# A change to a kernel

A Trainium2 kernel in raw Bass. Each change is traced through the code before it is run; then its result is given, and at the end why.

## The inputs

From the reference program:

~~~python
kernel_name = 'mk_seq_preln_d1_jaxref_r4_29c9e0'
_drawn_inputs = setup_inputs
def setup_inputs(seed: int=0):
    np.random.seed(seed)
    _w = jnp.asarray
    def _L0_attn_setup():
        import jax, jax.numpy as jnp
        import numpy as np
        NUM_HEADS = 16
        def _l2_normalize_complex(z):
            n = jnp.sqrt(jnp.sum(jnp.abs(z) ** 2, axis=-1, keepdims=True))
            return z / n
        key = jax.random.key(seed)
        k1, k2, k3, k4 = jax.random.split(key, 4)
        B, S, D = (4, 1024, 512)
        scale = 1.0 / np.sqrt(D)
        return {'x': jax.random.normal(k1, (B, S, D), dtype=jnp.float32), 'W_q': jax.random.normal(k2, (D, D), dtype=jnp.float32) * scale, 'W_kv': jax.random.normal(k3, (D, D), dtype=jnp.float32) * scale, 'W_o': jax.random.normal(k4, (D, D), dtype=jnp.float32) * scale}
    _L0_attn_in = _L0_attn_setup()
    def _L0_ffn_setup():
        import jax, jax.numpy as jnp
        import numpy as np
        B, S, H, I = (1, 64, 512, 1536)
        def _quantized_matmul(x, w, scale):
            wq = w.astype(jnp.float8_e4m3fn).astype(x.dtype)
            y = jnp.einsum('bsi,io->bso', x, wq)
            return y * scale
        key = jax.random.key(seed)
        ks = jax.random.split(key, 7)
        return {'x': jax.random.normal(ks[0], (B, S, H), dtype=jnp.float32), 'gate_w': jax.random.normal(ks[1], (H, I), dtype=jnp.float32) * 0.02, 'up_w': jax.random.normal(ks[2], (H, I), dtype=jnp.float32) * 0.02, 'down_w': jax.random.normal(ks[3], (I, H), dtype=jnp.float32) * 0.02, 'gate_scale': jax.random.uniform(ks[4], (I,), dtype=jnp.float32, minval=0.5, maxval=1.5), 'up_scale': jax.random.uniform(ks[5], (I,), dtype=jnp.float32, minval=0.5, maxval=1.5), 'down_scale': jax.random.uniform(ks[6], (H,), dtype=jnp.float32, minval=0.5, maxval=1.5)}
    _L0_ffn_in = _L0_ffn_setup()
    _d = {'L0_attn_x': _L0_attn_in['x'], 'L0_attn_W_q': _L0_attn_in['W_q'], 'L0_attn_W_kv': _L0_attn_in['W_kv'], 'L0_attn_W_o': _L0_attn_in['W_o'], 'L0_ffn_gate_w': _L0_ffn_in['gate_w'], 'L0_ffn_up_w': _L0_ffn_in['up_w'], 'L0_ffn_down_w': _L0_ffn_in['down_w'], 'L0_ffn_gate_scale': _L0_ffn_in['gate_scale'], 'L0_ffn_up_scale': _L0_ffn_in['up_scale'], 'L0_ffn_down_scale': _L0_ffn_in['down_scale']}
    _x0 = _d['L0_attn_x']
    _d['L0_attn_x'] = jax.random.normal(jax.random.fold_in(jax.random.key(seed), 1), (4, 512, 512), dtype=_x0.dtype)
    del _x0
    return _d
def setup_inputs(seed=0):
    import zlib
    import numpy as np
    out = dict(_drawn_inputs(seed))
    spreads = {}
    factors = {}
    for name, (base, spread) in spreads.items():
        noise = np.random.default_rng([zlib.crc32(name.encode()), seed]).standard_normal(out[name].shape)
        drawn = base * np.exp(spread * noise) if base else spread * noise
        out[name] = jnp.asarray(drawn.astype(out[name].dtype))
    for name, factor in factors.items():
        out[name] = (out[name] * factor).astype(out[name].dtype)
    return out
~~~

## The kernel

This version passes the check below. Parts that the changes do not touch are left out, as marked.

~~~python
import numpy as np
import concourse.bass as bass
from concourse import mybir
from contextlib import ExitStack
F32 = mybir.dt.float32
F32R = mybir.dt.float32r
F16 = mybir.dt.float16
F8 = mybir.dt.float8e4
ALU = mybir.AluOpType
ACT = mybir.ActivationFunctionType
AX = mybir.AxisListType
P = 128
NB = 4
NT = 4
KT = 4
# ... lines 16 to 18 left out
HD = 32
EPS = 1e-5
def constants():
    n = np.arange(HD)[:, None]
    j = np.arange(16)[None, :]
    ang = 2.0 * np.pi * n * j / HD
    alt = np.where(n[:, 0] % 2 == 0, 1.0, -1.0)
    fre, fim = np.sqrt(2.0) * np.cos(ang), -np.sqrt(2.0) * np.sin(ang)
    fre[:, 0], fim[:, 0] = 1.0, alt
    ire, iim = np.cos(ang) / HD, -np.sin(ang) / HD
    ire[:, 0], iim[:, 0] = 1.0 / HD, alt / HD
    fwd = np.zeros((P, P))
    inv = np.zeros((P, P))
    for h in range(4):
# ... lines 33 to 45 stand in the diff
    order = [("heads", 0, g) for g in range(2)] + [("fold", 0, k) for k in range(KT)]
    order += [("qk", 0, 0, 0), ("qk", 0, 1, 0)] + [("heads", 1, g) for g in range(2)]
    order += [("fold", 1, k) for k in range(KT)]
    order += [("qk", 0, t, w) for t in range(NT) for w in range(2) if t > 1 or w > 0]
    order += [("size",)] + [("wo", j) for j in range(KT)] + [("tri", 0, 0), ("tri", 0, 1)]
    order += [("pT", 0, 0), ("tri", 0, 2), ("tri", 0, 3), ("pT", 0, 1), ("o", 0, 0), ("pT", 0, 2), ("o", 0, 1),
# ... lines 52 to 60 stand in the diff
        order += [("o", b, 3)]
    at, before, last = {}, {}, {}
    for n, piece in enumerate(order):
        at[piece] = n % 8 if n < first else n % 2
        before[piece] = last.get(at[piece])
        last[at[piece]] = piece
    leaves = {}
    for n, piece in enumerate(order[:first]):
        leaves[n % 8] = piece
    return at, before, leaves
def build(nc, x, w_q, w_kv, woT, gate_w, up_w, down_w, gs_d, us_d, ds_d, cst_d, cst2_d, id_d, out):
    ctx = ExitStack()
    with ctx:
        def sb(name, shape, dt):
            return ctx.enter_context(nc.sbuf_tensor(name, shape, dt))
        def sem(name):
            return ctx.enter_context(nc.semaphore(name))
        cst = sb("cst", [P, 384], F32)
        gu = sb("gu", [P, 3, 8, 512], F16)
# ... lines 80 to 87 stand in the diff
        ks = sb("ks", [P, 2, NT, 512], F16)
        tu = sb("tu", [P, 2, 512], F32)
        pT = sb("pT", [P, 2, 512], F32R)
        h = sb("h", [P, 3, NT, 512], F32)
        hT = sb("hT", [P, 2, 2, KT, 512], F16)
# ... lines 93 to 96 left out
        zT = sb("zT", [P, NT, 2, 512], F16)
# ... lines 98 to 101 left out
        ones = sb("ones", [P, P], F32)
        size = sb("size", [P, 8], F32)
        half = sb("half", [P, 4, 1024], F8)
        near = sb("near", [P, 2, 1024], F8)
        own = sb("own", [P, 6, 512], F32)
        bst = sb("bst", [P, 8, 6], F32)
        mv1 = sb("mv1", [P, NT, 2], F32)
# ... lines 109 to 112 left out
        E1 = sb("E1", [P, 3, NT], F32)
        sc = sb("sc", [P, NT, 32], F32)
# ... lines 115 to 120 stand in the diff
        cst2 = sl[:, :, :].rearrange("p a n -> p (a n)")[:, 0:384]
        inv = cst2[:, 0:128]
# ... lines 123 to 132 left out
        ba = [bank("ba0"), bank("ba1")] + [bg, bu] + bd
        s_fold, s_qk, s_tri, s_pT, s_o = (sem("pe_" + n) for n in ("fold", "qk", "tri", "pT", "o"))
        s_g, s_u, s_d, s_wohi, s_wolo = (sem("pe_" + n) for n in ("g", "u", "d", "wohi", "wolo"))
        a_wf, a_xh, a_sq, a_cp, a_ks, a_row = (sem("act_" + n) for n in ("wf", "xh", "sq", "cp", "ks", "row"))
        a_ws, a_rt0 = sem("act_ws"), sem("act_rt0")
        s_size, a_size, a_unit, v_size, v_inv, p_ones = (
            sem(n) for n in ("pe_size", "act_size", "act_unit", "dve_size", "dve_inv", "pool_ones"))
        a_pT, a_hT, a_silu, a_fu, a_wohi, a_wolo = (sem("act_" + n) for n in ("pT", "hT", "silu", "fu", "wohi", "wolo"))
        a_rt1, a_rt2, a_tr, a_minus, a_half = (sem("act_" + n) for n in ("rt1", "rt2", "tr", "minus", "half"))
        v_one, v_zero, v_ws, v_head, v_wf = (sem("dve_" + n) for n in ("one", "zero", "ws", "head", "wf"))
        v_r1, v_xn, v_xl, s_heads = sem("dve_r1"), sem("dve_xn"), sem("dve_xl"), sem("pe_heads")
        v_sum, v_mv1, v_n1, v_kn, v_qn, v_T, v_U = (sem("dve_" + n) for n in ("sum", "mv1", "n1", "kn", "qn", "T", "U"))
        v_pT, v_h, v_mv2, v_n2, v_hn, v_hT = (sem("dve_" + n) for n in ("pT", "h", "mv2", "n2", "hn", "hT"))
        v_half = sem("dve_half")
        v_f, v_fu, v_y, v_out, v_near, v_rd = (
            sem("dve_" + n) for n in ("f", "fu", "y", "out", "near", "rd"))
        p_xl, p_carry, p_ks, p_re, p_im, p_z, p_out = (
            sem("pool_" + n) for n in ("xl", "carry", "ks", "re", "im", "z", "out"))
        d_xT = [sem(f"d_xT{t}") for t in range(NT)]
        d_x = [[sem(f"d_x{s}{t}") for t in range(NT)] for s in range(3)]
        d_o = [[sem(f"d_o{s}{t}") for t in range(NT)] for s in range(3)]
        d_w = [sem(f"d_w{n}") for n in range(NPR)]
        d_raw = [[sem(f"d_raw{w}{f}") for f in range(KT)] for w in range(2)]
# ... lines 156 to 161 stand in the diff
            for w, src in ((0, gate_w), (1, up_w)):
                pairs.append((src[P * j:P * j + P, :],
# ... lines 164 to 166 left out
        AT, BEFORE, LEAVES = tenancies()
        places = {"n0": raw[0], "n1": stage, "x2": h[:, 2, :, :], "g1": raw[1], "g2": woR, "e": own}
        def stage_at(n):
            name, half = STAGE[n]
# ... lines 171 to 175 left out
        def part_at(buf, n):
            part = buf[:, n % (4 if buf is half else 2), :]
# ... lines 178 to 182 left out
        def rounded(n):
            return v_rd, n + 1
# ... lines 185 to 188 left out
        def emptied(piece):
            kind, *at = piece
            if kind == "size":
                return v_size, 1
            if kind == "heads":
                return v_head, 3 * (2 * at[0] + at[1]) + 1
            if kind == "fold":
                return v_wf, 4 * at[0] + at[1] + 1
            if kind == "wo":
# ... lines 198 to 203 stand in the diff
        def d_done(n, t):
            if n < NB * NI - 3:
                return 4 * n + t + 1
            return 4 * (NB * NI - 3) + LAST.index((t, n % NI)) + 1
        T_OWN = [False, True, False, True] + [True] * 12
        def pT_at(b, t):
            return zT[:, t, :, :] if b == 0 else z_parts(t)
# ... lines 211 to 223 left out
        def xs_free(e, b, t):
            if 4 * b + t > 1:
                was_b, was_t = divmod(4 * b + t - 2, NT)
                e.wait_ge(d_xT[was_t], 32 * (was_b + 1))
# ... lines 228 to 233 stand in the diff
        SUM = "vavavava"
        def summed(j):
            return (v_ws if SUM[j] == "v" else a_ws), SUM[:j + 1].count(SUM[j])
        def folded(w, k):
            return 7 * w + KT + k
        def raw_rows(j):
            return raw[j // KT][:, j % KT, :]
        def vacant(e, piece):
            if BEFORE[piece] is not None:
                e.wait_ge(*emptied(BEFORE[piece]))
# ... lines 244 to 247 left out
        def pe_heads(e, w, g):
# ... lines 249 to 254 left out
            e.matmul(ba[AT["heads", w, g]][:, 0:2], heads, wsum[:, j:j + 2], start=True, stop=True).then_inc(s_heads, 1)
        def pe_fold(e, w, f):
            j = KT * w + f
            e.wait_ge(v_head, 3 * (j // 2) + 2 + j % 2)
            for k in range(KT):
# ... lines 260 to 263 left out
                if k == KT - 1 or f == KT - 1:
                    m.then_inc(s_fold, 1)
        def pe_qk(e, b, t, w):
            i = AT["qk", b, t, w]
            vacant(e, ("qk", b, t, w))
            for k in range(KT):
                for part_x, part_w in ((0, 0), (0, 1), (1, 0)):
                    if k == 0 and part_x == part_w:
                        e.wait_ge(d_xT[t], 32 * (b + 1))
                    if b == 0 and t == 0 and part_x == part_w:
                        e.wait_ge(v_wf, 4 * w + k + 1)
# ... lines 275 to 280 stand in the diff
            vacant(e, ("tri", b, t))
            e.wait_ge(p_ks, 4 * b + t + 1)
            if b == 0 and t == 0:
                e.wait_ge(a_tr, 1)
            for s in tiles:
                for part in range(2):
                    c = e.matmul(ba[i][:, :], tr16[:, 0 if s == t else 1, :], ks[:, part, s, :],
                                 start=s == tiles[0] and part == 0, stop=s == t and part == 1)
            c.then_inc(s_tri, 1)
        def pe_pT(e, b, t):
            i = AT["pT", b, t]
            vacant(e, ("pT", b, t))
            e.wait_ge(p_z, 4 * b + t + 1)
# ... lines 294 to 298 left out
        def pe_o(e, b, t):
            i = AT["o", b, t]
            src = pT_at(b, t)
# ... lines 302 to 326 left out
        def pe_wo_low(e, j):
# ... lines 328 to 331 left out
            e.matmul(ba[i][:, :], minus[:, :], wo[:, 0, j, :], start=False, stop=True,
                     skip_group_check=True).then_inc(s_wolo, 1)
# ... lines 334 to 380 left out
        def tensor_program(e):
# ... lines 382 to 461 left out
            pe_o(e, 1, 3)
            pe_down(e, 9)
# ... lines 464 to 470 stand in the diff
                    pe_qk(e, nxt, 1, 1)
# ... lines 472 to 480 stand in the diff
                pe_gate_up(e, b, 2)
                if nxt < NB:
# ... lines 483 to 516 left out
        def act_sum_w(e, j):
            e.wait_ge(d_raw[j // KT][j % KT], 16)
            e.activation(tu[:, j // 2 % 2, :], raw_rows(j), ACT.Abs, accum_out=wsum[:, j:j + 1]).then_inc(a_ws, 1)
        def act_root0(e, b, ts):
            piece = roots_of(b, ts[0])
            e.wait_ge(v_r1, 2 * piece + 1)
            e.activation(E1[:, 1, ts[0]:ts[-1] + 1], E1[:, 0, ts[0]:ts[-1] + 1], ACT.Sqrt).then_inc(a_rt0, 1)
        def act_xh(e, b, t):
            e.wait_ge(v_xn, 4 * b + t + 1)
            xs_free(e, b, t)
            e.activation(xs[:, t % 2, 0, :], xn[:, t % 2, :], ACT.Copy).then_inc(a_xh, 1)
        def act_wf(e, w, k):
            e.wait_ge(s_fold, folded(w, k))
            e.activation(wf[:, w, 0, k, :], ba[AT["fold", w, k]][:, :], ACT.Copy).then_inc(a_wf, 1)
        def act_qk(e, b, t, w):
            n = number(b, t, w)
            i = AT["qk", b, t, w]
            e.wait_ge(s_qk, n + 1)
            if n > 1:
                e.wait_ge(v_sum, n - 1)
            if b > 0 and t == 0:
                e.wait_ge(p_z, 4 * b)
            e.activation(tu[:, n % 2, :], ba[i][:, :], ACT.Square).then_inc(a_sq, 1)
            if b > 0:
                if w == 0 and b == 1:
                    e.wait_ge(s_pT, t + 1)
                elif w == 0:
                    e.wait_ge(s_o, 4 * (b - 1) + t + 1)
# ... lines 545 to 550 stand in the diff
            e.activation(Q[:, g, :], S[:, g, :], ACT.Sqrt).then_inc(a_rt1, 1)
        def act_sqrt2(e, b, ts):
# ... lines 553 to 556 left out
        def act_ks(e, b, t):
# ... lines 558 to 565 left out
            if b > 0:
                for part in range(2):
                    e.wait_ge(d_hT[part], 64 * b)
            e.activation(ks[:, 0, t, :], qk[:, t, 1, :], ACT.Copy).then_inc(a_ks, 1)
        def act_row(e, b, t):
# ... lines 571 to 573 left out
            e.activation(qk[96:128, t, 1, :], ba[AT["tri", b, t]][96:128, :], ACT.Copy).then_inc(a_row, 1)
            e.wait_ge(a_row, 3 * (b - 1) + t + 1)
            e.dma_start(qk[0:1, t, 1, :], qk[127:128, t, 1, :]).then_inc(d_carry, 16)
        def act_pT(e, t):
            e.wait_ge(s_pT, t + 1)
            e.activation(pT_at(0, t)[:, 0, :], ba[AT["pT", 0, t]][:, :], ACT.Copy).then_inc(a_pT, 1)
# ... lines 580 to 635 left out
        def scalar_program(e):
# ... lines 637 to 763 left out
            act_xh(e, 2, 1)
            act_fu(e, 10)
            act_xh(e, 2, 2)
# ... lines 767 to 770 left out
            act_hT(e, 1, 2)
            act_hT(e, 1, 3)
# ... lines 773 to 800 stand in the diff
                if nxt < NB:
                    act_ks(e, nxt, 1)
# ... lines 803 to 816 left out
                act_silu(e, b * NI + 6)
                if nxt < NB:
# ... lines 819 to 824 stand in the diff
                if nxt < NB:
                    act_hT(e, nxt, 0)
# ... lines 827 to 832 left out
                    act_hT(e, nxt, 2)
                    act_hT(e, nxt, 3)
# ... lines 835 to 850 stand in the diff
            e.tensor_reduce(wsum[:, j:j + 1], raw_rows(j), AX.X, ALU.add,
                            apply_absolute_value=True).then_inc(v_ws, 1)
        def dve_head(e, w, g):
            j = KT * w + 2 * g
            e.wait_ge(s_heads, 2 * w + g + 1)
            e.reciprocal(per_head[:, j:j + 2], ba[AT["heads", w, g]][:, 0:2]).then_inc(v_head, 1)
            e.wait_ge(v_head, 3 * (2 * w + g) + 1)
            for n in (j, j + 1):
                e.tensor_scalar(fs[:, n, :], fwd, per_head[:, n:n + 1], None, ALU.mult).then_inc(v_head, 1)
        def dve_zero(e):
            e.memset(ks[:, 0, 0, :], 0.0).then_inc(v_zero, 1)
        def dve_wf(e, w, k):
            e.wait_ge(a_wf, 4 * w + k + 1)
            e.tensor_tensor(wf[:, w, 1, k, :], ba[AT["fold", w, k]][:, :], wf[:, w, 0, k, :],
                            ALU.subtract).then_inc(v_wf, 1)
        def dve_round(e, n):
            e.wait_ge(d_w[n], 16)
            e.tensor_scalar(part_at(near, n), stage_at(n), 2.0, -2.0, ALU.min, ALU.max, saturate=False).then_inc(v_near, 1)
            e.wait_ge(*clamped(n))
            e.wait_ge(*halved(n))
            e.scalar_tensor_tensor(out=pairs[n][1], in0=part_at(half, n), scalar=1.0, in1=part_at(near, n),
                                   op0=ALU.max, op1=ALU.mult).then_inc(v_rd, 1)
        def dve_sum(e, b, t, w):
            n = number(b, t, w)
            v = tu[:, n % 2, :].rearrange("p (c j) -> p c j", c=NH)
            e.wait_ge(a_sq, n + 1)
            e.tensor_reduce(S[:, t, NH * w:NH * w + NH], v, AX.X, ALU.add).then_inc(v_sum, 1)
        def dve_stats1(e, b, t):
            e.wait_ge(*x_landed(b, t))
            e.bn_stats(bst[:, t, :], h[:, b % 3, t, :]).then_inc(v_mv1, 1)
            e.wait_ge(v_mv1, 2 * (4 * b + t) + 1)
            e.bn_aggr(mv1[:, t, :], bst[:, t, :]).then_inc(v_mv1, 1)
        def dve_root0_head(e, b, ts):
            g = slice(ts[0], ts[-1] + 1)
            e.wait_ge(v_mv1, 2 * (4 * b + ts[-1]) + 2)
            e.tensor_scalar(E1[:, 0, g], mv1[:, g, 1], EPS, None, ALU.add).then_inc(v_r1, 1)
        def dve_root0_tail(e, b, ts):
            g = slice(ts[0], ts[-1] + 1)
            piece = roots_of(b, ts[0])
            e.wait_ge(a_rt0, piece + 1)
            e.reciprocal(E1[:, 2, g], E1[:, 1, g]).then_inc(v_r1, 1)
        def dve_xn(e, b, t):
            e.wait_ge(v_r1, 2 * roots_of(b, t) + 2)
            if 4 * b + t > 1:
# ... lines 895 to 900 stand in the diff
        def dve_refine(e, sem_, at, e_ap, q_ap, y_ap, a_ap, out_ap):
            e.reciprocal(y_ap, q_ap).then_inc(sem_, 1)
            e.wait_ge(sem_, at + 1)
            e.scalar_tensor_tensor(out=a_ap, in0=y_ap, scalar=-0.5, in1=y_ap, op0=ALU.mult, op1=ALU.mult).then_inc(sem_, 1)
            e.wait_ge(sem_, at + 2)
            e.tensor_tensor(a_ap, a_ap, e_ap, ALU.mult).then_inc(sem_, 1)
            e.wait_ge(sem_, at + 3)
            e.scalar_tensor_tensor(out=out_ap, in0=a_ap, scalar=1.5, in1=y_ap, op0=ALU.add, op1=ALU.mult).then_inc(sem_, 1)
        def dve_norm_tail(e, b, ts):
            g = slice(ts[0], ts[-1] + 1)
            piece = n1_of(b, ts[0])
            e.wait_ge(a_rt1, piece + 1)
            dve_refine(e, v_n1, 4 * piece, S[:, g, :], Q[:, g, :], y0[:, g, :], Q[:, g, :], sc[:, g, :])
        def head_scale(t, w):
# ... lines 915 to 921 stand in the diff
            n = 4 * b + t
            bank_ = ba[AT["tri", b, t]]
            qn, own = qk[:, t, 0, :], T_OWN[n]
            buf = tu if own else ff
            T, U = buf[:, 0, :], buf[:, 1, :]
# ... lines 927 to 930 left out
            if b > 0:
                e.wait_ge(p_z, n)
            elif t > 1:
                e.wait_ge(p_z, t - 1)
            if own:
                e.wait_ge(v_sum, 8 * (b + 1))
            e.tensor_tensor(T, qn, bank_[:, :], ALU.mult).then_inc(v_T, 1)
            (q_re, q_im), (c_re, c_im) = split_parts(qn), split_parts(bank_[:, :])
            u_re, u_im = split_parts(U)
            e.tensor_tensor(u_re, q_re, c_im, ALU.mult).then_inc(v_T, 1)
            e.tensor_tensor(u_im, q_im, c_re, ALU.mult).then_inc(v_U, 1)
        def dve_pT(e, t):
            e.wait_ge(a_pT, t + 1)
            dst = pT_at(0, t)
            e.tensor_tensor(dst[:, 1, :], ba[AT["pT", 0, t]][:, :], dst[:, 0, :], ALU.subtract).then_inc(v_pT, 1)
        def dve_wo_size(e):
            e.wait_ge(s_size, 1)
            e.tensor_reduce(size[:, 4:5], ba[AT["size",]][:, 0:KT], AX.X, ALU.add).then_inc(v_size, 1)
# ... lines 949 to 1033 left out
        def vector_program(e):
# ... lines 1035 to 1207 left out
            dve_xn(e, 2, 3)
# ... lines 1209 to 1211 left out
            dve_fu(e, 11)
            dve_hT(e, 1, 2)
# ... lines 1214 to 1250 stand in the diff
                dve_fu(e, b * NI + 2)
                if nxt < NB:
                    dve_zl(e, nxt, 0)
                    dve_scale(e, nxt, 2, 1)
                dve_f(e, b * NI + 4)
                if nxt < NB:
                    dve_scale(e, nxt, 2, 0)
# ... lines 1258 to 1263 stand in the diff
                dve_f(e, b * NI + 5)
                if nxt < NB:
                    dve_o(e, nxt, 0)
                dve_fu(e, b * NI + 4)
                if nxt < NB:
                    dve_scale(e, nxt, 3, 0)
                dve_f(e, b * NI + 6)
                dve_fu(e, b * NI + 5)
# ... lines 1272 to 1279 stand in the diff
                    dve_o(e, nxt, 3)
                    dve_ln2_head(e, nxt, range(NT))
                dve_fu(e, b * NI + 6)
                if nxt < NB:
                    dve_ln2_tail(e, nxt, range(NT))
                    dve_hn(e, nxt, 0)
# ... lines 1286 to 1304 stand in the diff
                if nxt < NB:
# ... lines 1306 to 1325 stand in the diff
            dve_scale_out(e, NB - 1, 3)
            dve_out(e)
        def pool_ones(e):
            e.memset(ones[:, :], 1.0).then_inc(p_ones, 1)
        def pool_xl(e, b, t):
# ... lines 1331 to 1336 stand in the diff
                e.wait_ge(d_carry, 16 * (3 * (b - 1) + t))
                e.tensor_tensor(qk[0:1, t, 1, :], qk[0:1, t, 1, :], qk[0:1, t - 1, 1, :], ALU.add).then_inc(p_carry, 1)
            e.wait_ge(a_ks, 4 * b + t + 1)
            e.tensor_tensor(ks[:, 1, t, :], qk[:, t, 1, :], ks[:, 0, t, :], ALU.subtract).then_inc(p_ks, 1)
        def pool_product(e, b, t):
            n = 4 * b + t
            buf = tu if T_OWN[n] else ff
            qn = qk[:, t, 0, :]
# ... lines 1345 to 1347 left out
            e.tensor_tensor(q_re, t_re, t_im, ALU.subtract).then_inc(p_re, 1)
            e.tensor_tensor(q_im, u_re, u_im, ALU.add).then_inc(p_im, 1)
            e.wait_ge(p_re, n + 1)
            e.wait_ge(p_im, n + 1)
            e.tensor_copy(slot_0(qn), slot_0(buf[:, 0, :])).then_inc(p_z, 1)
        def pool_out(e, b, t):
            hh = h[:, b % 3, t, :]
            e.wait_ge(v_y, 4 * b + t + 1)
            e.tensor_tensor(hh, y_at(b, t), hh, ALU.add).then_inc(p_out, 1)
        def pool_out_half(e):
            hh = h[:, (NB - 1) % 3, 2, 256:512]
            e.wait_ge(v_y, 4 * (NB - 1) + 3)
            e.tensor_tensor(hh, sl[:, 0, 256:512], hh, ALU.add).then_inc(p_out, 1)
        def gpsimd_program(e):
# ... lines 1362 to 1389 left out
            for b in range(1, NB):
# ... lines 1391 to 1395 left out
                if nxt < NB:
# ... lines 1397 to 1400 left out
                    pool_product(e, nxt, 1)
                    pool_product(e, nxt, 2)
# ... lines 1403 to 1412 stand in the diff
        def sp_xT(e, b, t):
            if b > 1:
                e.wait_ge(s_qk, number(b - 2, t, 1) + 1)
            e.wait_ge(a_xh, 4 * b + t + 1)
            for part in range(2):
# ... lines 1418 to 1423 stand in the diff
                e.wait_ge(s_fold, folded(0, KT - 1))
                e.wait_ge(*rounded(1))
            elif b == 1:
                e.wait_ge(*rounded(14))
            else:
                e.wait_ge(s_u, NI * (b - 1))
            for part in range(2):
                e.dma_start(hT[:, b % 2, part, :, P * t:P * t + P], ks[:, part, t, :], transpose=True).then_inc(d_hT[part], 16)
# ... lines 1432 to 1436 left out
        def sp_x(e, b, t):
            if b == 2:
                e.wait_ge(*rounded(2 + t // 2))
# ... lines 1440 to 1442 left out
        def sp_weights(e, n):
            before = stage_before(n)
            if before is not None:
                e.wait_ge(*rounded(before))
            elif STAGE[n][0] == "n0":
                e.wait_ge(s_fold, folded(0, KT - 1))
# ... lines 1449 to 1473 left out
        def sync_program(e):
# ... lines 1475 to 1541 left out
            for b in range(1, NB):
# ... lines 1543 to 1553 left out
                if nxt < NB:
                    sp_zT(e, nxt, 0)
                    sp_zT(e, nxt, 1)
# ... lines 1557 to 1573 stand in the diff
                e.wait_ge(d_o[0][t], 16 * 2)
                e.wait_ge(d_o[1][t], 16)
# ... lines 1576 to 1624 left out
~~~

## The check

Each version is built for the chip and then run in the instruction-level simulator with its race detector on. The run must end, and the outputs must be finite and agree with the reference within bounds. A version can fail by a data race, a semaphore race, a deadlock, NaN or inf, wrong values, a read of memory that it has not written, or a refusal by the build. The simulator fills memory that was never written with NaN and refuses most reads of bytes that still belong to an earlier tile.

## Change 1, to the kernel above

~~~diff
--- before.py
+++ after.py
@@ -33,13 +33,17 @@
         r = slice(HD * h, HD * h + HD)
         fwd[r, r] = np.concatenate([fre, fim], 1)
         inv[r, r] = np.concatenate([ire, iim], 1)
-    heads = np.kron(np.eye(4), np.ones((HD, HD))) / 2.0 ** 14
+    heads = np.kron(np.eye(4), np.ones((HD, HD))) / 2.0 ** 13
     ident = np.eye(P)
     tri = np.triu(np.ones((P, P)))
     ones = np.ones((P, P))
     return (np.concatenate([fwd, heads, ident], 1).astype(np.float32),
             np.concatenate([inv, tri, ones], 1).astype(np.float32))
 NPR = 18
+SEVEN = (1, 6, 2, 7, 5, 4, 3)
+X_BLOCK = {1: 0, 2: 2, 4: 4, 5: 6, 6: 8, 7: 10, 3: 12}
+X_PIECE = {1: 0, 2: 0, 4: 1, 5: 1, 6: 1, 7: 2, 3: 2}
+X_COLS = ((0, 512), (512, 1280), (1280, 1792))
 STAGE = (("n0", 0), ("n0", 1), ("x2", 0), ("x2", 1), ("g1", 0), ("g1", 1), ("g2", 0), ("g2", 1), ("e", 0),
          ("e", 1), ("e", 2), ("n1", 0), ("n1", 1), ("n1", 0), ("n1", 1), ("e", 0), ("e", 1), ("e", 2))
 def tenancies():
@@ -52,9 +56,12 @@
               ("pT", 0, 3), ("o", 0, 2), ("o", 0, 3), ("qk", 1, 0, 0), ("qk", 1, 0, 1)]
     first = len(order)
     for b in range(1, NB):
-        if b > 1:
-            order += [("qk", b, 0, w) for w in range(2)]
-        order += [("qk", b, t, w) for t in (1, 2, 3) for w in range(2)]
+        if b == NB - 1:
+            order += [("seven", j, p) for j in range(2) for p in SEVEN]
+        else:
+            if b > 1:
+                order += [("qk", b, 0, w) for w in range(2)]
+            order += [("qk", b, t, w) for t in (1, 2, 3) for w in range(2)]
         order += [("tri", b, 0)]
         for t in range(NT):
             order += ([("o", b, t - 1)] if t else []) + ([("tri", b, t + 1)] if t < NT - 1 else [])
@@ -80,8 +87,7 @@
         dw = sb("dw", [P, NI, 512], F32R)
         wf = sb("wf", [P, 2, 2, KT, 512], F16)
         wo = sb("wo", [P, 2, KT, 512], F16)
-        xn = sb("xn", [P, 2, 512], F32)
-        xs = sb("xs", [P, 2, 2, 512], F16)
+        xw = sb("xw", [P, 4096], F16)
         xT = sb("xT", [P, 2, 2, KT, 512], F16)
         fs = sb("fs", [P, 8, P], F32)
         qk = sb("qk", [P, NT, 2, 512], F32)
@@ -115,6 +121,18 @@
         E2 = sb("E2", [P, 5, NT], F32)
         wsum = sb("wsum", [P, 8], F32)
         per_head = sb("per_head", [P, 8], F32)
+        xn = xw[:, 0:2048].bitcast(F32).rearrange("p (a n) -> p a n", a=2)
+        xs = xw[:, 2048:4096].rearrange("p (t a n) -> p t a n", t=2, a=2)
+        xs7 = xw[:, 0:3584].rearrange("p (a n) -> p a n", a=2)
+        xts = xT[:, :, :, :, :].rearrange("p b a k n -> p (b a k n)")[:, 0:7168].rearrange("p (a k n) -> p a k n", a=2, k=14)
+        whole = own[:, 4:6, :].rearrange("p a n -> p (a n)")
+        halves = half[:, :, :].rearrange("p a n -> p (a n)").bitcast(F32)
+        slots = [halves[:, 0:512], whole[:, 0:512], whole[:, 512:1024], halves[:, 512:1024]]
+        w_sum = {1: zT[:, 0:2, :, :], 2: zT[:, 2:4, :, :],
+                 3: own[:, 0:2, :].rearrange("p a n -> p (a n)").bitcast(F16).rearrange("p (a k n) -> p a k n", a=2, k=2),
+                 4: own[:, 2:4, :].rearrange("p a n -> p (a n)").bitcast(F16).rearrange("p (a k n) -> p a k n", a=2, k=2)}
+        p1 = fs[:, :, :].rearrange("p a n -> p (a n)").rearrange("p (a n) -> p a n", a=2)
+        u3 = near[:, :, :].rearrange("p a n -> p (a n)").bitcast(F32)
         fwd = cst[:, 0:128]
         heads = cst[:, 128:256]
         ident = cst[:, 256:384]
@@ -156,6 +174,10 @@
         d_hT = [sem("d_hT_high"), sem("d_hT_low")]
         d_zT = [sem(f"d_zT{t}") for t in range(NT)]
         a_zh, v_zl = sem("act_zh"), sem("dve_zl")
+        s_seven, a_p1, a_xh7, p_xl7, a_th, v_tl = (
+            sem(n) for n in ("pe_seven", "act_p1", "act_xh7", "pool_xl7", "act_th", "dve_tl"))
+        v_t, v_x7, v_s7, v_u2, v_u3, v_c = (sem("dve_" + n) for n in ("t", "x7", "s7", "u2", "u3", "c"))
+        d_x7 = [sem(f"d_x7{n}") for n in range(3)]
         d_cst, d_cst2, d_id, d_wo, d_sc, d_carry = (sem("d_" + n) for n in ("cst", "cst2", "id", "wo", "sc", "carry"))
         pairs = []
         for j in range(NI // 2):
@@ -198,6 +220,10 @@
                 return a_wolo, at[0] + 1
             if kind == "qk":
                 return a_cp, number(*at) + 1
+            if kind == "seven":
+                j, p = at
+                return {1: (a_p1, j + 1), 6: (v_u2, j + 1), 2: (a_cp, 25 + j), 7: (v_u3, j + 1), 5: (v_c, 3 * j + 1),
+                        4: (v_c, 3 * j + 2), 3: (v_c, 3 * j + 3)}[p]
             return {"tri": v_U, "pT": v_pT, "o": v_h}[kind], 4 * at[0] + at[1] + 1
         LAST = [(t, i) for t in range(3) for i in (NI - 3, NI - 2)] + [(t, NI - 1) for t in range(3)]
         LAST += [(3, i) for i in (NI - 3, NI - 2, NI - 1)]
@@ -228,6 +254,8 @@
         def x_low_done(b, t):
             return (v_xl, 1) if (b, t) == (0, 0) else (p_xl, 4 * b + t)
         def number(b, t, w):
+            if b == NB - 1:
+                return 8 * b + 4 * (t % 2) + (0, 3, 2, 1)[2 * (t // 2) + w]
             return 2 * w + t if b == 0 and t < 2 else 8 * b + 2 * t + w
         def roots_of(b, t):
             return t if b == 0 else NT - 1 + b
@@ -275,6 +303,21 @@
                     m = e.matmul(ba[i][:, :], xT[:, b % 2, part_x, k, P * t:P * t + P], wf[:, w, part_w, k, :],
                                  start=k == 0 and part_x == part_w, stop=k == KT - 1 and part_x == 1)
             m.then_inc(s_qk, 1)
+        def pe_seven(e, j, p):
+            i, n = AT["seven", j, p], 7 * j + SEVEN.index(p)
+            held = {1: wf[:, 0, :, 0:2, :], 2: wf[:, 0, :, 2:4, :], 3: wf[:, 1, :, 2:4, :], 4: w_sum[4],
+                    5: w_sum[1], 6: w_sum[2], 7: w_sum[3]}[p]
+            vacant(e, ("seven", j, p))
+            e.wait_ge(d_x7[X_PIECE[p]], 32 * (j + 1))
+            if n == 1:
+                e.wait_ge(v_tl, 8)
+            first = p not in (2, 3)
+            for k in range(2):
+                for part_x, part_w in ((0, 0), (0, 1), (1, 0)):
+                    m = e.matmul(ba[i][:, :], xts[:, part_x, X_BLOCK[p] + k, P * j:P * j + P], held[:, part_w, k, :],
+                                 start=first and k == 0 and part_x == part_w, stop=k == 1 and part_x == 1,
+                                 skip_group_check=True)
+            m.then_inc(s_seven, 1)
         def pe_tri(e, b, t):
             i = AT["tri", b, t]
             tiles = range(t + 1) if b == 0 else (t,)
@@ -464,7 +507,7 @@
             pe_down(e, 10)
             for b in range(1, NB):
                 nxt = b + 1
-                if nxt < NB:
+                if nxt < NB - 1:
                     pe_qk(e, nxt, 0, 0)
                     pe_qk(e, nxt, 0, 1)
                     pe_qk(e, nxt, 1, 0)
@@ -472,9 +515,13 @@
                     pe_qk(e, nxt, 2, 0)
                     pe_qk(e, nxt, 2, 1)
                     pe_qk(e, nxt, 3, 0)
+                elif nxt < NB:
+                    for j in range(2):
+                        for p in SEVEN:
+                            pe_seven(e, j, p)
                 pe_gate_up(e, b, 0)
                 pe_down(e, b * NI - 1)
-                if nxt < NB:
+                if nxt < NB - 1:
                     pe_qk(e, nxt, 3, 1)
                 pe_gate_up(e, b, 1)
                 pe_down(e, b * NI)
@@ -545,6 +592,41 @@
                 else:
                     e.wait_ge(v_hT, 4 * (b - 1) + t + 1)
             e.activation(qk[:, t, w, :], ba[i][:, :], ACT.Copy).then_inc(a_cp, 1)
+        def act_th(e, k, n):
+            if k == 0 and n == 1:
+                e.wait_ge(s_o, 4)
+                e.wait_ge(*rounded(17))
+            e.wait_ge(v_t, 8 * k + {1: 3, 3: 5, 2: 6, 4: 8}[n])
+            e.activation(w_sum[n][:, 0, k, :], slots[n - 1], ACT.Copy).then_inc(a_th, 1)
+        def act_xh7(e, j, n):
+            e.wait_ge(v_x7, 2 * (j + 1)) if n == 0 else e.wait_ge(v_s7, 4 * j + 2 * n)
+            if j == 0 and n == 0:
+                for was_t in (2, 3):
+                    e.wait_ge(d_xT[was_t], 32 * (NB - 1))
+            if j > 0:
+                e.wait_ge(d_x7[n], 32)
+            lo, hi = X_COLS[n]
+            src = (slots[0], whole[:, 256:1024], slots[3])[n]
+            e.activation(xs7[:, 0, lo:hi], src, ACT.Copy).then_inc(a_xh7, 1)
+        def act_p1(e, j):
+            e.wait_ge(s_seven, 7 * j + 1)
+            if j == 0:
+                e.wait_ge(s_fold, folded(1, KT - 1))
+            e.activation(p1[:, j, :], ba[AT["seven", j, 1]][:, :], ACT.Copy).then_inc(a_p1, 1)
+        def act_sq7(e, t, w):
+            n = number(NB - 1, t, w)
+            if (t, w) == (t % 2, 0):
+                e.wait_ge(a_cp, 25 + t)
+            else:
+                e.wait_ge(v_c, 3 * (t % 2) + {(1, 1): 1, (1, 0): 2, (0, 1): 3}[t // 2, w])
+            e.wait_ge(v_sum, n - 1)
+            if n == 8 * (NB - 1):
+                e.wait_ge(p_z, 4 * (NB - 1))
+            e.activation(tu[:, n % 2, :], qk[:, t, w, :], ACT.Square).then_inc(a_sq, 1)
+        def act_first7(e, j):
+            e.wait_ge(s_seven, 7 * j + 3)
+            e.wait_ge(s_o, 4 * (NB - 2) + j + 1)
+            e.activation(qk[:, j, 0, :], ba[AT["seven", j, 2]][:, :], ACT.Copy).then_inc(a_cp, 1)
         def act_sqrt1(e, b, ts):
             g = slice(ts[0], ts[-1] + 1)
             e.wait_ge(v_sum, 8 * b + 2 * ts[-1] + 2)
@@ -773,28 +855,48 @@
             act_xh(e, 2, 3)
             for b in range(1, NB):
                 nxt = b + 1
-                if nxt < NB:
+                if nxt < NB - 1:
                     act_qk(e, nxt, 0, 0)
                     act_qk(e, nxt, 0, 1)
                     act_qk(e, nxt, 1, 0)
+                    act_th(e, 0, 1)
                     act_qk(e, nxt, 1, 1)
+                    act_th(e, 0, 3)
                     act_qk(e, nxt, 2, 0)
+                    act_th(e, 0, 2)
+                    act_th(e, 0, 4)
+                    act_th(e, 1, 1)
+                    act_th(e, 1, 3)
+                    act_th(e, 1, 2)
+                elif nxt < NB:
+                    for j in range(2):
+                        act_p1(e, j)
+                        act_first7(e, j)
+                        act_sq7(e, j, 0)
+                        act_sq7(e, 2 + j, 1)
+                        act_sq7(e, 2 + j, 0)
+                        act_sq7(e, j, 1)
                 act_silu(e, b * NI)
-                if nxt < NB:
+                if nxt < NB - 1:
                     act_qk(e, nxt, 2, 1)
                     act_qk(e, nxt, 3, 0)
+                elif nxt < NB:
+                    act_sqrt1(e, nxt, range(NT))
                 act_fu(e, b * NI)
-                if nxt < NB:
+                if nxt < NB - 1:
                     act_qk(e, nxt, 3, 1)
                 act_silu(e, b * NI + 1)
                 if nxt < NB:
-                    act_sqrt1(e, nxt, range(NT))
+                    if nxt < NB - 1:
+                        act_sqrt1(e, nxt, range(NT))
                     act_ks(e, nxt, 0)
                 act_fu(e, b * NI + 1)
                 act_silu(e, b * NI + 2)
                 if nxt < NB:
                     act_row(e, nxt, 0)
                 act_silu(e, b * NI + 3)
+                if b + 2 < NB:
+                    act_th(e, 1, 4)
                 if nxt < NB:
                     act_zh(e, nxt, 0)
                 act_fu(e, b * NI + 2)
@@ -819,6 +921,11 @@
                     act_zh(e, nxt, 3)
                 act_fu(e, b * NI + 6)
                 act_silu(e, b * NI + 7)
+                if b + 2 < NB:
+                    act_root0(e, b + 2, range(NT))
+                    act_xh7(e, 0, 0)
+                    act_xh7(e, 0, 1)
+                    act_xh7(e, 0, 2)
                 if nxt < NB:
                     act_sqrt2(e, nxt, range(NT))
                 act_silu(e, b * NI + 8)
@@ -835,16 +942,12 @@
                 act_silu(e, b * NI + 10)
                 act_fu(e, b * NI + 9)
                 if b + 2 < NB:
-                    act_root0(e, b + 2, range(NT))
-                    act_xh(e, b + 2, 0)
+                    act_xh7(e, 1, 0)
+                    act_xh7(e, 1, 1)
+                    act_xh7(e, 1, 2)
                 act_fu(e, b * NI + 10)
                 act_silu(e, b * NI + 11)
-                if b + 2 < NB:
-                    act_xh(e, b + 2, 1)
-                    act_xh(e, b + 2, 2)
                 act_fu(e, b * NI + 11)
-                if b + 2 < NB:
-                    act_xh(e, b + 2, 3)
             act_out(e)
         def dve_sum_w(e, j):
             e.wait_ge(d_raw[j // KT][j % KT], 16)
@@ -895,6 +998,65 @@
                 e.wait_ge(*x_low_done(*divmod(4 * b + t - 2, NT)))
             e.tensor_scalar(xn[:, t % 2, :], h[:, b % 3, t, :], mv1[:, t, 0:1], E1[:, 2, t:t + 1], ALU.subtract,
                             ALU.mult).then_inc(v_xn, 1)
+        def dve_t(e, k, n):
+            q, c, c2, q2 = ((0, k), (1, k), (1, 2 + k), (0, 2 + k))
+            whole_of = {1: q, 2: c, 4: c2, 7: q2}
+            slot_of = {1: 0, 2: 2, 4: 1, 7: 3}
+            if n in whole_of:
+                w, kk = whole_of[n]
+                if k == 0 and n == 1:
+                    e.wait_ge(*rounded(17))
+                if k > 0:
+                    e.wait_ge(v_tl, {1: 1, 2: 2, 4: 3, 7: 4}[n])
+                if n == 1 and k == 0:
+                    e.wait_ge(v_wf, 8)
+                e.tensor_tensor(slots[slot_of[n]], wf[:, w, 0, kk, :], wf[:, w, 1, kk, :], ALU.add).then_inc(v_t, 1)
+                return
+            e.wait_ge(v_t, 8 * k + n - 1)
+            out, a, b_ = {3: (0, 2, 0), 5: (2, 1, 2), 6: (1, 1, 0), 8: (3, 3, 1)}[n]
+            e.tensor_tensor(slots[out], slots[a], slots[b_], ALU.subtract).then_inc(v_t, 1)
+        def dve_tl(e, k, n):
+            at = {1: 0, 3: 1, 2: 2, 4: 3}[n]
+            e.wait_ge(a_th, 4 * k + at + 1)
+            e.tensor_tensor(w_sum[n][:, 1, k, :], slots[n - 1], w_sum[n][:, 0, k, :], ALU.subtract).then_inc(v_tl, 1)
+        def dve_x7(e, j, half_):
+            b, t = NB - 1, j + 2 * half_
+            if j == 0 and half_ == 0:
+                e.wait_ge(v_r1, 2 * roots_of(b, t) + 2)
+                e.wait_ge(v_tl, 8)
+            if j > 0:
+                e.wait_ge(p_xl7, 3)
+            e.tensor_scalar(slots[half_], h[:, b % 3, t, :], mv1[:, t, 0:1], E1[:, 2, t:t + 1], ALU.subtract,
+                            ALU.mult).then_inc(v_x7, 1)
+        def dve_s7(e, j, n):
+            a, b_, s12, s34 = slots
+            out, p, q, how = {1: (s12[:, 0:256], b_[:, 0:256], b_[:, 256:512], ALU.add),
+                              2: (s12[:, 256:512], s12[:, 0:256], a[:, 0:256], ALU.subtract),
+                              3: (s34[:, 0:256], a[:, 0:256], b_[:, 0:256], ALU.subtract),
+                              4: (s34[:, 256:512], a[:, 256:512], s12[:, 256:512], ALU.subtract)}[n]
+            e.wait_ge(v_x7, 2 * j + 2)
+            if n in (2, 4):
+                e.wait_ge(v_s7, 4 * j + n // 2)
+            e.tensor_tensor(out, p, q, how).then_inc(v_s7, 1)
+        def dve_u2(e, j):
+            e.wait_ge(s_seven, 7 * j + 2)
+            e.wait_ge(a_p1, j + 1)
+            e.tensor_tensor(p1[:, j, :], ba[AT["seven", j, 6]][:, :], p1[:, j, :], ALU.add).then_inc(v_u2, 1)
+        def dve_u3(e, j):
+            e.wait_ge(s_seven, 7 * j + 4)
+            e.wait_ge(v_u2, j + 1)
+            if j == 0:
+                e.wait_ge(*rounded(17))
+            e.tensor_tensor(u3, ba[AT["seven", j, 7]][:, :], p1[:, j, :], ALU.add).then_inc(v_u3, 1)
+        def dve_c(e, j, p):
+            t, w, other = {5: (2 + j, 1, u3), 4: (2 + j, 0, u3), 3: (j, 1, p1[:, j, :])}[p]
+            e.wait_ge(s_seven, 7 * j + {5: 5, 4: 6, 3: 7}[p])
+            if w == 0:
+                e.wait_ge(s_o, 4 * (NB - 2) + t + 1)
+            else:
+                e.wait_ge(v_hT, 4 * (NB - 2) + t + 1)
+            e.wait_ge(v_u3, j + 1)
+            e.tensor_tensor(qk[:, t, w, :], ba[AT["seven", j, p]][:, :], other, ALU.add).then_inc(v_c, 1)
         def dve_xl(e):
             e.wait_ge(a_xh, 1)
             e.tensor_tensor(xs[:, 0, 1, :], xn[:, 0, :], xs[:, 0, 0, :], ALU.subtract).then_inc(v_xl, 1)
@@ -915,7 +1077,12 @@
             return sc[:, t, NH * w:NH * w + NH].unsqueeze(2).broadcast_to([P, NH, HD])
         def dve_scale(e, b, t, w):
             e.wait_ge(v_n1, 4 * n1_of(b, t) + 4)
-            e.wait_ge(a_cp, number(b, t, w) + 1)
+            if b < NB - 1:
+                e.wait_ge(a_cp, number(b, t, w) + 1)
+            elif (t // 2, w) == (0, 0):
+                e.wait_ge(a_cp, 25 + t)
+            else:
+                e.wait_ge(v_c, 6)
             e.tensor_tensor(split_heads(qk[:, t, w, :]), split_heads(qk[:, t, w, :]), head_scale(t, w),
                             ALU.mult).then_inc(v_kn if w else v_qn, 1)
         def dve_product(e, b, t):
@@ -1214,37 +1381,75 @@
             dve_hT(e, 1, 3)
             for b in range(1, NB):
                 nxt = b + 1
-                if nxt < NB:
+                if nxt < NB - 1:
                     dve_sum(e, nxt, 0, 0)
+                    dve_t(e, 0, 1)
                     dve_sum(e, nxt, 0, 1)
+                    dve_t(e, 0, 2)
+                    dve_t(e, 0, 3)
                     dve_sum(e, nxt, 1, 0)
+                    dve_t(e, 0, 4)
+                    dve_t(e, 0, 5)
                     dve_sum(e, nxt, 1, 1)
+                    dve_t(e, 0, 6)
+                    dve_t(e, 0, 7)
                     dve_sum(e, nxt, 2, 0)
+                    dve_t(e, 0, 8)
+                    dve_tl(e, 0, 1)
+                    dve_t(e, 1, 1)
+                    dve_tl(e, 0, 3)
+                    dve_t(e, 1, 2)
+                    dve_t(e, 1, 3)
+                    dve_tl(e, 0, 2)
+                    dve_t(e, 1, 4)
+                    dve_t(e, 1, 5)
+                    dve_t(e, 1, 6)
+                elif nxt < NB:
+                    for j in range(2):
+                        dve_u2(e, j)
+                        dve_u3(e, j)
+                        dve_sum(e, nxt, j, 0)
+                        dve_c(e, j, 5)
+                        dve_c(e, j, 4)
+                        dve_sum(e, nxt, 2 + j, 1)
+                        dve_c(e, j, 3)
+                        dve_sum(e, nxt, 2 + j, 0)
+                        dve_sum(e, nxt, j, 1)
                 dve_f(e, b * NI)
                 dve_scale_out(e, b - 1, 0)
                 dve_fu(e, b * NI)
-                if nxt < NB:
+                if nxt < NB - 1:
                     dve_sum(e, nxt, 2, 1)
                 dve_scale_out(e, b - 1, 1)
-                if nxt < NB:
+                if nxt < NB - 1:
                     dve_sum(e, nxt, 3, 0)
                 dve_scale_out(e, b - 1, 2)
                 dve_scale_out(e, b - 1, 3)
-                if nxt < NB:
+                if nxt < NB - 1:
                     dve_sum(e, nxt, 3, 1)
+                elif nxt < NB:
+                    dve_norm_tail(e, nxt, range(NT))
+                    dve_scale(e, nxt, 0, 1)
                 dve_f(e, b * NI + 1)
-                if nxt < NB:
+                if nxt < NB - 1:
                     dve_norm_tail(e, nxt, range(NT))
                     dve_scale(e, nxt, 0, 1)
                 if b + 2 < NB:
                     dve_stats1(e, b + 2, 0)
                 dve_fu(e, b * NI + 1)
+                if b + 2 < NB:
+                    dve_tl(e, 0, 4)
+                    dve_t(e, 1, 7)
                 if nxt < NB:
                     dve_scale(e, nxt, 0, 0)
                     dve_scale(e, nxt, 1, 1)
                 dve_f(e, b * NI + 2)
                 if nxt < NB:
                     dve_product(e, nxt, 0)
+                if b + 2 < NB:
+                    dve_t(e, 1, 8)
+                    dve_tl(e, 1, 1)
+                    dve_tl(e, 1, 3)
                 dve_f(e, b * NI + 3)
                 if nxt < NB:
                     dve_scale(e, nxt, 1, 0)
@@ -1258,6 +1463,11 @@
                     dve_product(e, nxt, 1)
                     dve_scale(e, nxt, 3, 1)
                 dve_fu(e, b * NI + 3)
+                if b + 2 < NB:
+                    dve_tl(e, 1, 2)
+                    dve_tl(e, 1, 4)
+                    dve_stats1(e, b + 2, 1)
+                    dve_stats1(e, b + 2, 2)
                 if nxt < NB:
                     dve_zl(e, nxt, 1)
                     dve_product(e, nxt, 2)
@@ -1272,8 +1482,19 @@
                 if nxt < NB:
                     dve_product(e, nxt, 3)
                     dve_zl(e, nxt, 2)
+                if b + 2 < NB:
+                    dve_stats1(e, b + 2, 3)
+                    dve_root0_head(e, b + 2, range(NT))
+                if nxt < NB:
                     dve_zl(e, nxt, 3)
                     dve_o(e, nxt, 1)
+                if b + 2 < NB:
+                    dve_root0_tail(e, b + 2, range(NT))
+                    dve_x7(e, 0, 0)
+                    dve_x7(e, 0, 1)
+                    for n in (1, 2, 3, 4):
+                        dve_s7(e, 0, n)
+                if nxt < NB:
                     dve_o(e, nxt, 2)
                 dve_f(e, b * NI + 7)
                 if nxt < NB:
@@ -1286,19 +1507,11 @@
                 dve_f(e, b * NI + 8)
                 if nxt < NB:
                     dve_hT(e, nxt, 0)
-                if b + 2 < NB:
-                    dve_stats1(e, b + 2, 1)
-                if nxt < NB:
                     dve_hn(e, nxt, 1)
                 dve_fu(e, b * NI + 7)
-                if b + 2 < NB:
-                    dve_stats1(e, b + 2, 2)
                 if nxt < NB:
                     dve_hn(e, nxt, 2)
                     dve_hT(e, nxt, 1)
-                if b + 2 < NB:
-                    dve_stats1(e, b + 2, 3)
-                if nxt < NB:
                     dve_hn(e, nxt, 3)
                     dve_hT(e, nxt, 2)
                 dve_f(e, b * NI + 9)
@@ -1306,20 +1519,15 @@
                     dve_hT(e, nxt, 3)
                 dve_fu(e, b * NI + 8)
                 if b + 2 < NB:
-                    dve_root0_head(e, b + 2, range(NT))
+                    dve_x7(e, 1, 0)
+                    dve_x7(e, 1, 1)
+                    for n in (1, 2, 3, 4):
+                        dve_s7(e, 1, n)
                 dve_fu(e, b * NI + 9)
-                if b + 2 < NB:
-                    dve_root0_tail(e, b + 2, range(NT))
-                    dve_xn(e, b + 2, 0)
-                    dve_xn(e, b + 2, 1)
                 dve_f(e, b * NI + 10)
                 dve_fu(e, b * NI + 10)
-                if b + 2 < NB:
-                    dve_xn(e, b + 2, 2)
                 dve_f(e, b * NI + 11)
                 dve_fu(e, b * NI + 11)
-                if b + 2 < NB:
-                    dve_xn(e, b + 2, 3)
             for t in range(3):
                 dve_scale_out(e, NB - 1, t)
             dve_out_half(e)
@@ -1331,6 +1539,16 @@
             e.wait_ge(a_xh, 4 * b + t + 1)
             xs_free(e, b, t)
             e.tensor_tensor(xs[:, t % 2, 1, :], xn[:, t % 2, :], xs[:, t % 2, 0, :], ALU.subtract).then_inc(p_xl, 1)
+        def pool_xl7(e, j, n):
+            lo, hi = X_COLS[n]
+            src = (slots[0], whole[:, 256:1024], slots[3])[n]
+            e.wait_ge(a_xh7, 3 * j + n + 1)
+            if j == 0 and n == 0:
+                for was_t in (2, 3):
+                    e.wait_ge(d_xT[was_t], 32 * (NB - 1))
+            if j > 0:
+                e.wait_ge(d_x7[n], 32)
+            e.tensor_tensor(xs7[:, 1, lo:hi], src, xs7[:, 0, lo:hi], ALU.subtract).then_inc(p_xl7, 1)
         def pool_ks(e, b, t):
             if b > 0 and t > 0:
                 e.wait_ge(v_kn, 4 * b + t + 1)
@@ -1403,10 +1621,9 @@
                     pool_ks(e, nxt, 3)
                     pool_product(e, nxt, 3)
                 if b + 2 < NB:
-                    pool_xl(e, b + 2, 0)
-                    pool_xl(e, b + 2, 1)
-                    pool_xl(e, b + 2, 2)
-                    pool_xl(e, b + 2, 3)
+                    for j in range(2):
+                        for n in range(3):
+                            pool_xl7(e, j, n)
             pool_out(e, NB - 1, 0)
             pool_out(e, NB - 1, 1)
             pool_out_half(e)
@@ -1418,6 +1635,14 @@
                 if part == 1:
                     e.wait_ge(*x_low_done(b, t))
                 e.dma_start(xT[:, b % 2, part, :, P * t:P * t + P], xs[:, t % 2, part, :], transpose=True).then_inc(d_xT[t], 16)
+        def sp_x7(e, j, n):
+            lo, hi = X_COLS[n]
+            if j == 0 and n == 0:
+                e.wait_ge(s_qk, 8 * (NB - 1))
+            for part in range(2):
+                e.wait_ge((a_xh7, p_xl7)[part], 3 * j + n + 1)
+                e.dma_start(xts[:, part, lo // P:hi // P, P * j:P * j + P], xs7[:, part, lo:hi],
+                            transpose=True).then_inc(d_x7[n], 16)
         def sp_hT(e, b, t):
             e.wait_ge(v_hT, 4 * b + t + 1)
             if b == 0:
@@ -1557,17 +1782,18 @@
                     sp_zT(e, nxt, 2)
                     sp_zT(e, nxt, 3)
                 if b + 2 < NB:
-                    sp_xT(e, b + 2, 0)
-                if nxt < NB:
+                    sp_x7(e, 0, 0)
+                    sp_x7(e, 0, 1)
+                    sp_x7(e, 0, 2)
+                if nxt < NB:
+                    sp_hT(e, nxt, 0)
                     sp_hT(e, nxt, 1)
-                if b + 2 < NB:
-                    sp_xT(e, b + 2, 1)
-                    sp_xT(e, b + 2, 2)
-                    sp_xT(e, b + 2, 3)
-                if nxt < NB:
-                    sp_hT(e, nxt, 0)
                     sp_hT(e, nxt, 2)
                     sp_hT(e, nxt, 3)
+                if b + 2 < NB:
+                    sp_x7(e, 1, 0)
+                    sp_x7(e, 1, 1)
+                    sp_x7(e, 1, 2)
             for t in (0, 1, 3):
                 sp_out(e, NB - 1, t)
             for t in range(NT):
~~~

### Trace

1. Diff in order.
- `heads` is divided by 2^13 instead of 2^14. `SEVEN`, `X_BLOCK`, `X_PIECE` and `X_COLS` are new.
- `tenancies` replaces the qk pieces of block 3 by 14 "seven" pieces.
- `xn` and `xs` become views of `xw`. New views: `xs7`, `xts`, `whole`, `halves`, `slots`, `w_sum`, `p1`, `u3`.
- Fifteen semaphores are added, with new branches in `emptied` and `number`.
- New functions: `pe_seven`, `act_th`, `act_xh7`, `act_p1`, `act_sq7`, `act_first7`, `dve_t`, `dve_tl`, `dve_x7`, `dve_s7`, `dve_u2`, `dve_u3`, `dve_c`, `pool_xl7`, `sp_x7`.
- `dve_scale` gets new waits, and all five programs are reordered.

2. Algebra. With `slots` = 0..3, `dve_t` gives slot0 = c−q = T1, slot2 = c2−c = T3, slot1 = c2−T1 = T2 and slot3 = q2−T2 = −T4. `dve_s7` gives S1 = A21+A22, S2 = S1−A11, S3 = A11−A21 and S4 = A12−S2. Pieces: P1 = A11·Q(0:2), P2 = A12·Q(2:4), P3 = S4·K(2:4), P4 = A22·(−T4), P5 = S1·T1, P6 = S2·T2, P7 = S3·T3. Outputs: C11 = P1+P2 in PSUM; C22 = P5+U3; C21 = P4+U3 (the sign is already in T4); C12 = (P5+P3)+U2. This is Winograd's form, and `dve_c` writes (2+j,1), (2+j,0), (j,1) accordingly.

3. Do the columns match `X_BLOCK`? Piece 0 is `slots[0]`: blocks 0–1 A11, 2–3 A12. Piece 1 is `whole[:, 256:1024]`: A22, S1, S2 at blocks 4, 6, 8. Piece 2 is S3, S4 at 10, 12. All seven entries and `X_PIECE` agree.

4. View sizes. `xw` has 4096 F16: `xn` takes 0:2048 (1024 F32), `xs` 2048:4096, `xs7` 3584. `xts` is 2·14·256 = 7168 of 8192. `halves` is 4096 bytes = 1024 F32, `u3` 2048 bytes = 512 F32, `p1` 1024 F32. `xw` is as large as the two buffers it replaces, so SBUF does not grow.

5. PSUM tenancy. The order 1,6,2,7,5,4,3 alternates X,Y,X,Y,X,Y,X. P2 lands on P1's bank and P3 on P5's, each with `start=False`. At j=1 the banks swap and both pairs still coincide. The Trainium skill's PSUM page says a matmul without the first flag adds where the bits are set, and P1 or P5 set them over all 512 columns. Can P2 land before P1 is copied out? `vacant` waits a_p1 ≥ j+1. Can P3 land before `dve_c(5)`? It waits v_c ≥ 3j+1. The seventh piece at j=1 is number 14, so the parity of the later pieces is unchanged.

6. `number` for block 3: (j,0)→24+4j, (2+j,1)→+1, (2+j,0)→+2, (j,1)→+3. `act_sq7` and the `dve_sum` calls are issued in exactly this order. Block 3 ends with v_sum 32, which `act_sqrt1` wants (24+6+2).

7. Loop b=2, by hand for j=0. PE P1; ACT p1 → a_p1=1; PE P6, then P2 (a_p1). DVE u2 (s_seven 2) → PE P7 may start; ACT first7 (s_seven 3) → a_cp 25 → PE P5. DVE u3 (s_seven 4), sum 24 (a_sq 25 from sq7, which needs a_cp 25, v_sum 23, p_z 12). c5, c4. ACT sq n=25 needs v_c 1, v_sum 24: met. DVE sum 25, c3 (s_seven 7, after v_c 1). ACT n=26 needs v_c 2, v_sum 25; DVE sum 26; ACT n=27 needs v_c 3, v_sum 26; sum 27. At j=1, P1 waits v_c 2 and n=28 needs v_sum 27. No cycle. `u3` is overwritten at j=1 only after s_seven 11, itself behind v_c 3.

8. Loop b=1, T pieces. ACT qk 16,17,18, th(0,1) wants v_t 3; DVE has sum 16, t1, sum 17, t2, t3: met. qk 19 wants v_sum 18; th(0,3) wants v_t 5 after sum 18. qk 20 wants v_sum 19; th(0,2) v_t 6 after sum 19; th(0,4) v_t 8 after sum 20. th(1,1), th(1,3), th(1,2) want 11, 13, 14; DVE reaches these with tl(0,1), tl(0,3), tl(0,2) between, each behind its a_th. t(1,7) waits v_tl 4, after tl(0,4). th(1,4) wants 16, produced before `dve_f(b*NI+3)`. The a_th order 1,3,2,4 matches `at` in `dve_tl`.

9. Overwrites of old owners. `slots`, `own` and `near` wait `rounded(17)`; the printed steady loop has no rounding, so that wait does not follow itself. `zT` waits s_o ≥ 4, the last block-0 read by `pe_o`. Lines 211 to 223, with `z_parts`, are left out; `pT_at` shows `zT` used only for b=0. `p1` waits the last fold.

10. `xs7` over `xn`/`xs`: ACT and Pool both wait d_xT[2], d_xT[3] ≥ 96, three blocks of two 16-count DMAs. The part-1 transfer waits `x_low_done`, so Pool's reads of `xn` are finished too. `xts` over both `xT` halves: SP waits s_qk ≥ 24, every pe_qk there is. For j=1 the writers of `xs7` wait d_x7[n] ≥ 32, a full count, as the DMA page requires, and the DMA fills other columns.

11. `dve_x7(1,·)` overwrites `slots` after p_xl7 ≥ 3, and each of those waited a_xh7, so both readers are done. At j=0 it waits v_tl 8, after all T slots are read.

12. Does `dve_root0_tail` block DVE? It wants a_rt0 7, issued by ACT after silu(b*NI+7). That needs gate_up 7, which needs f(6) and down(b*NI+5), hence fu(5); both are earlier on DVE. `dve_o(1)` also precedes it. The stats of block 3 need the x loads; the contiguous SP lines from sp_zT on contain none, so they are in lines 1543 to 1553, left out, before sp_zT. SP then runs x7(0), hT(0..3), x7(1); x7(0) needs no hT. No cycle shows.

13. WAR on `qk`: `act_first7` and `dve_c` carry the same s_o and v_hT thresholds as `act_qk`. `dve_scale` waits v_c 6 or a_cp 25+t, and v_n1 puts it after the squares. `pe_seven` p=6 waits v_tl 8, covering all sums; p=1 and p=2 read only `wf`.

14. Range: halving the weights leaves head-normalised q and k unchanged, since each head is divided by its norm. Sums of up to four blocks stay far inside F16. The split high/low form keeps the error small.

15. Weighing. No printed line shows a missing order or a wrong count. The riskiest access is the transpose into `xts` over both `xT` parities, closed by `e.wait_ge(s_qk, 8 * (NB - 1))`. What remains is left-out users of `own`, `half`, `zT` and `fs`. The forecast is a pass.

Verdict before the run: it passes the check (chance of passing: 82 in 100).

### Result

The version passed the check. It also gave the right result on a Trainium2 chip.

## Why change 1 passed

A near version deadlocked:

~~~text
DeadlockException: Deadlock detected!
simulate(): machine quiescent with 25 timeline(s) still parked — deadlock:
  core 0 I-1277: parked on SemWait { wait: SyncWait { sync_type: semaphore, id: 113, ant_name: Some("act_cp"), wait_mode: sem_ge_imm, wait_value: Some(20), wait_reg: None }, receive_overhead_ns: 12 }
  core 0 I-213: parked on SemWait { wait: SyncWait { sync_type: semaphore, id: 170, ant_name: Some("pool_out"), wait_mode: sem_ge_imm, wait_value: Some(1), wait_reg: None }, receive_overhead_ns: 0 }
[cut]
~~~

From that version to this one:

~~~diff
--- before.py
+++ after.py
@@ -859,15 +859,14 @@
                     act_qk(e, nxt, 0, 0)
                     act_qk(e, nxt, 0, 1)
+                    act_qk(e, nxt, 1, 0)
                     act_th(e, 0, 1)
-                    act_qk(e, nxt, 1, 0)
+                    act_qk(e, nxt, 1, 1)
                     act_th(e, 0, 3)
+                    act_qk(e, nxt, 2, 0)
                     act_th(e, 0, 2)
-                    act_qk(e, nxt, 1, 1)
                     act_th(e, 0, 4)
-                    act_qk(e, nxt, 2, 0)
                     act_th(e, 1, 1)
                     act_th(e, 1, 3)
                     act_th(e, 1, 2)
-                    act_th(e, 1, 4)
                 elif nxt < NB:
                     for j in range(2):
@@ -897,4 +896,6 @@
                     act_row(e, nxt, 0)
                 act_silu(e, b * NI + 3)
+                if b + 2 < NB:
+                    act_th(e, 1, 4)
                 if nxt < NB:
                     act_zh(e, nxt, 0)
~~~

The tightest place is the block-3 weight sums interleaved with block 2's squares. ACT and Vector each run in order, and each waits on the other. `act_th(e, 0, 2)` wants v_t 6. On Vector the sixth `dve_t` follows `dve_sum(e, nxt, 1, 1)`, which is n = 19 and waits a_sq 20. The passing ACT list issues `act_qk(e, nxt, 1, 1)` before `act_th(e, 0, 2)`, so a_sq reaches 20 first.

The near version put `act_th(e, 0, 2)` before that `act_qk`. ACT then held the square that Vector needed, and Vector held the T piece that ACT needed. n = 19's copy never ran, which fits I-1277 parked on act_cp at 20, the `number + 1` that `emptied` gives for that piece. The wait on pool_out is likely downstream.

By the code, two more cycles stood there. `act_th(e, 0, 4)` wants v_t 8, behind n = 20, whose `act_qk(e, nxt, 2, 0)` came after it. `act_th(e, 1, 4)` wants v_t 16, which on Vector comes after `dve_sum(e, nxt, 2, 1)`, n = 21, whose `act_qk(e, nxt, 2, 1)` was queued after it on ACT. No run shows these two alone. The rule, in-order queues whose waits must not form a circle, comes from the code and the skill pages' strict-FIFO statement; the message confirms the stop.

The trace in hindsight. Step 8 decided it: it runs the ACT and Vector lists against each other and gives th(0,2) v_t 6 after sum 19, th(0,4) v_t 8 after sum 20 and th(1,4) v_t 16, the very waits that the near version broke. Recounting gives the same values, as it does for a_cp 25, v_sum 32, s_seven 11, s_qk 24 and d_xT 96.



Step 9 rested on left-out users of `own`, `half` and `zT`, and step 12 guessed where the block-3 x loads are issued. The pass settles for this program that no deadlock or reported race came from either; the chip run gave the right result.

To carry over. When conversions are interleaved into two in-order engines that feed each other, list both queues and check, for each count waited on, that the other engine's earlier entries need nothing queued behind that wait.
